# A change to a kernel

A Trainium2 kernel in Tile. Each change is traced through the code before it is run; then its result is given, and at the end why.

## The inputs

The reference program's inputs, by name, type and shape:

~~~text
L0_attn_x: float32 [1, 2048, 512]
L0_attn_ln1_g: float32 [512]
L0_attn_ln1_b: float32 [512]
L0_attn_ln2_g: float32 [512]
L0_attn_ln2_b: float32 [512]
L0_attn_tm_decay: float32 [512]
L0_attn_tm_first: float32 [512]
L0_attn_tm_mk: float32 [1, 1, 512]
L0_attn_tm_mv: float32 [1, 1, 512]
L0_attn_tm_mr: float32 [1, 1, 512]
L0_attn_Wk: float32 [512, 512]
L0_attn_Wv: float32 [512, 512]
L0_attn_Wr: float32 [512, 512]
L0_attn_Wo: float32 [512, 512]
L0_attn_cm_mk: float32 [1, 1, 512]
L0_attn_cm_mr: float32 [1, 1, 512]
L0_attn_Wkey: float32 [2048, 512]
L0_attn_Wval: float32 [512, 2048]
L0_attn_Wcr: float32 [512, 512]
L0_ffn_w_gate_up: float32 [4096, 512]
L0_ffn_w_down: float32 [512, 2048]
~~~

## The kernel

This version passes the check below.

~~~python
from collections import deque
from contextlib import ExitStack
import concourse.bass as bass
import concourse.tile as tile
from concourse import mybir
from concourse._compat import with_exitstack
from concourse.masks import make_identity
F32 = mybir.dt.float32
AF = mybir.ActivationFunctionType
ALU = mybir.AluOpType
I32 = mybir.dt.int32
SYNC = mybir.DependencyInfo(mybir.DependencyClass.Sync, mybir.DependencyReason.SCHED_ONLY)
P = 128
H = 512
NC = H // P
TB = 512
NT = TB // P
HB = TB // 2
EPS = 1e-5
PLAIN = 2
WAIT = 5
STEP = 1.72
SHARE = 0.88
WARM = 44
PP0 = -1e38
LN1G, LN1B, LN2G, LN2B, FIRST, MK, MV, MR, CK, CR = range(10)
NVEC = 10
WK, WV, WR, WO, WCR = range(5)
WKEY = 5
WVAL = 9
WG = 13
WU = 17
NW = 21
A11, A12, A22, A21, S1, S2, S3, S4 = range(8)
B11, B12, B21, B22, T1, T2, T4 = range(7)
T3 = B12
@with_exitstack
def rwkv_ffn_kernel(
    ctx: ExitStack,
    tc: tile.TileContext,
    x: bass.AP,
    vecs: bass.AP,
    w: bass.AP,
    wd: bass.AP,
    out: bass.AP,
):
    nc = tc.nc
    ntok = x.shape[0]
    NB = ntok // TB
    x_t = x.rearrange("(b t p) h -> b p t h", t=NT, p=P)
    out_t = out.rearrange("(b t p) h -> b p t h", t=NT, p=P)
    const = ctx.enter_context(tc.tile_pool(name="const", bufs=1))
    wring = ctx.enter_context(tc.tile_pool(name="wring", bufs=12))
    tokp = ctx.enter_context(tc.tile_pool(name="tokp", bufs=5))
    opp = ctx.enter_context(tc.tile_pool(name="opp", bufs=3))
    up = ctx.enter_context(tc.tile_pool(name="up", bufs=6))
    small = ctx.enter_context(tc.tile_pool(name="small", bufs=3))
    ps = ctx.enter_context(tc.tile_pool(name="ps", bufs=8, space=bass.MemoryType.PSUM))
    dram = ctx.enter_context(tc.tile_pool(name="dram", bufs=1, space=bass.MemoryType.DRAM))
    mixes = ctx.enter_context(ExitStack())
    htp = mixes.enter_context(tc.tile_pool(name="htp", bufs=2))
    prep = mixes.enter_context(tc.tile_pool(name="prep", bufs=6))
    pools = {"q": mixes.enter_context(tc.tile_pool(name="qp", bufs=30))}
    def q_tile(name):
        return pools["q"].tile([P, 2, HB], F32, tag="q", name=name)
    def u_tile(name):
        return up.tile([P, 2, HB], F32, tag="u", name=name)
    def tok_tile(name):
        return tokp.tile([P, NT, H], F32, tag="tok", name=name)
    def bank():
        return ps.tile([P, 2, HB], F32, tag="ps", name="ps")
    def scratch(name, n):
        return [
            dram.tile([P, 2 * HB], F32, tag=f"{name}_{k}", name=f"{name}_{k}") for k in range(n)
        ]
    def flat(t):
        return t.rearrange("p a b -> p (a b)")
    def parts(n):
        return [flat(w[n, k]) for k in range(4)]
    sums, sources = {}, {}
    for n in range(NW):
        sources[n], sums[n] = parts(n), scratch(f"sum{n}", 4)
    for k in range(4):
        sources["d", k] = [wd[q, k] for q in range(4)]
        sums["d", k] = scratch(f"d{k}", 4)
    for q in (A11, A12, A22, S1, S2, S3, S4):
        sources["dd", q] = [wd[q, k] if q < 4 else sums["d", k][q - 4] for k in range(4)]
        sums["dd", q] = scratch(f"dd{q}", 4)
    latest = []
    def paced(load):
        if latest:
            tc.add_manual_dep(load.ins, latest[0], SYNC, reason="pace")
    def raw_quarters(n, eng):
        raw = []
        for k in range(4):
            t = wring.tile([P, 2, HB], F32, tag="w", name="w")
            eng.dma_start(t, w[n, k])
            raw.append(t)
        return raw
    def prepare(n, own):
        raw = []
        for k in range(4):
            t = prep.tile([P, 2, HB], F32, tag="raw", name="raw") if own else q_tile("q")
            paced(nc.gpsimd.dma_start(flat(t), sources[n][k]))
            raw.append(t)
        yield 1
        a11, a12, a22, a21 = raw
        for k, o, i0, i1, op in (
            (0, a22, a21, a22, ALU.add),
            (2, a21, a11, a21, ALU.subtract),
            (1, a11, a22, a11, ALU.subtract),
            (3, a12, a12, a11, ALU.subtract),
        ):
            tt(o, i0, i1, op)
            nc.gpsimd.dma_start(sums[n][k], flat(o))
            yield
    def ring(src):
        t = wring.tile([P, 2, HB], F32, tag="w", name="w")
        nc.sync.dma_start(flat(t), src)
        return t
    def weight(n, q):
        if q >= 4:
            need_sums(n)
            return ring(sums[n][q - 4])
        return ring(sources[n][q])
    def down_weight(q, k):
        if k >= 4:
            need_sums(("dd", q))
            src = sums["dd", q][k - 4]
        elif q >= 4:
            need_sums(("d", k))
            src = sums["d", k][q - 4]
        else:
            src = wd[q, k]
        return ring(src).rearrange("p a (h c) -> p (a h) c", c=P)
    def load_x(b, queues=None):
        t = tok_tile("x")
        for k in range(NT):
            eng = queues[k] if queues else nc.sync
            paced(eng.dma_start(t[:, k, :], x_t[b][:, k, :]))
        return t
    spent = [0.0]
    slack = [0.0]
    put_off = deque()
    hot = deque()
    background = deque()
    def cost(n, fixed=0.135, per=0.00107):
        spent[0] += max(0.17, fixed + per * n)
    def later(fn, ticks=1):
        put_off.append([ticks - 1, fn])
    def flush_one():
        put_off.popleft()[1]()
    def flush():
        while put_off:
            flush_one()
    def step(item, wait):
        try:
            r = next(item[1])
        except StopIteration:
            item[4].remove(item)
            finished.add(item[2])
            return True
        return True if wait or r is None else None
    def run_one(wait):
        blocked = False
        for item in list(hot)[:1] + list(background)[:3]:
            ready = item[0]
            if ready is not None and not item[3]:
                if blocked or not ready():
                    blocked = True
                    continue
                item[3] = True
            if step(item, wait):
                return True
        assert not wait
        return False
    finished = set()
    preps = deque()
    credit = [0.0, 0.0]
    def prep_one():
        item = preps[0]
        if item[1] > 0:
            return False
        try:
            if next(item[2]) is not None:
                item[1] = WAIT
        except StopIteration:
            preps.popleft()
            finished.add(("sums", item[0]))
            if len(preps) > 1 and item[3] > 1:
                begin(preps[1])
            elif preps:
                begin(preps[0])
        return True
    def begin(item):
        if not item[4]:
            item[4] = True
            next(item[2])
            item[1] = WAIT
    def prepare_all(ns, own, depth):
        empty = not preps
        for n in ns:
            preps.append([n, 0, prepare(n, own), depth, False])
        if empty:
            for item in list(preps)[:depth]:
                begin(item)
    def need_sums(n):
        while ("sums", n) not in finished:
            begin(preps[0])
            preps[0][1] = 0
            prep_one()
    def due():
        for item in put_off:
            item[0] -= 1
        while put_off and put_off[0][0] < 0:
            put_off.popleft()[1]()
    def tick(length=STEP):
        for item in preps:
            item[1] -= 1
        slack[0] = max(min(slack[0] + SHARE * length - spent[0], 2.5), -2.5)
        spent[0] = 0.0
        credit[0] = min(credit[0] + credit[1], 2.0)
        while slack[0] > 0 and (hot or background or preps):
            go = False
            if preps and credit[0] >= 1 and prep_one():
                credit[0] -= 1
                go = True
            elif hot or background:
                go = run_one(False)
            slack[0] -= spent[0]
            spent[0] = 0.0
            if not go:
                break
    def push(name, gen, ready=None):
        background.append([ready, gen, name, False, background])
    def urgent(name, gen):
        hot.append([None, gen, name, False, hot])
    def need(name):
        while name not in finished:
            run_one(True)
        slack[0] = min(slack[0], 0.0)
        spent[0] = 0.0
    xin = {0: load_x(0, (nc.sync, nc.scalar, nc.sync, nc.scalar))}
    vec = const.tile([P, NVEC, NC], F32, name="vec")
    nc.scalar.dma_start(vec, vecs)
    first = {WK: raw_quarters(WK, nc.sync)}
    first[WR] = raw_quarters(WR, nc.scalar)
    first[WV] = raw_quarters(WV, nc.sync)
    ident = const.tile([P, P], F32, name="ident")
    make_identity(nc, ident)
    warm = const.tile([P, 1], F32, name="warm")
    nc.vector.memset(warm, 0.0)
    nc.scalar.activation(warm, warm, AF.Exp)
    pt = ps.tile([P, 2, HB], F32, tag="ps", name="warm")
    for _ in range(WARM):
        nc.tensor.transpose(pt[:, 0, 0:P], ident, ident)
    onem = const.tile([P, 5, NC], F32, name="onem")
    nfirst = const.tile([P, NC], F32, name="nfirst")
    def constants():
        nc.vector.tensor_scalar(onem, vec[:, MK : CR + 1, :], -1.0, 1.0, ALU.mult, ALU.add)
        nc.vector.tensor_scalar(nfirst, vec[:, FIRST, :], -1.0, PP0, ALU.mult, ALU.add)
    carry = {}
    for s in "ab":
        carry[s] = const.tile([P, NC, 1], F32, name=f"carry_{s}")
        nc.vector.memset(carry[s], 0.0)
    def vcol(row, c):
        return vec[:, row, c : c + 1]
    def size(ap):
        n = 1
        for d in ap.shape[1:]:
            n *= d
        return n
    def tt(out, a, b, op):
        nc.vector.tensor_tensor(out, a, b, op)
        cost(size(out))
    def ts(out, *args):
        nc.vector.tensor_scalar(out, *args)
        cost(size(out), 0.1, 0.00085)
    def stt(out, *args):
        nc.vector.scalar_tensor_tensor(out, *args)
        cost(size(out))
    def moments(src, mv):
        for t in range(src.shape[1]):
            st = small.tile([P, 6], F32, tag="st", name="st")
            nc.vector.bn_stats(st, src[:, t, :])
            nc.vector.bn_aggr(mv[:, t, :], st)
            cost(512)
            cost(0)
            yield
    def rsqrt(v, y, n):
        a = small.tile([P, n], F32, tag=f"a{n}", name="a")
        yi = y.bitcast(I32)
        ts(yi, v.bitcast(I32), 1, None, ALU.logical_shift_right)
        ts(yi, yi, -1.0, float(0x5F3759DF), ALU.mult, ALU.add)
        yield
        for _ in range(3):
            stt(a, y, -0.5, y, ALU.mult, ALU.mult)
            tt(a, a, v, ALU.mult)
            stt(y, a, 1.5, y, ALU.add, ALU.mult)
            yield
    def scaled(src, dst, mv, rstd):
        for t in range(NT):
            ts(
                dst[:, t, :],
                src[:, t, :],
                mv[:, t, 0:1],
                rstd[:, t : t + 1],
                ALU.subtract,
                ALU.mult,
            )
            yield
    def transposed(h, evacuate):
        for c in range(NC):
            pt = bank()
            flat = pt.rearrange("p a b -> p (a b)")
            for t in range(NT):
                nc.tensor.transpose(
                    flat[:, t * P : (t + 1) * P], h[:, t, c * P : (c + 1) * P], ident
                )
            evacuate(c, flat)
            spent[0] += 0.4
            yield
    def shifted_norm(s, h, hT, g, b):
        nc.vector.tensor_copy(hT[:, :, 0:1], carry[s])
        cost(0)
        def evacuate(c, pt):
            nc.scalar.activation(
                hT[:, c, 1:], pt, AF.Identity, bias=vcol(b, c), scale=vcol(g, c)
            )
        yield from transposed(h, evacuate)
        yield 1
        nc.vector.tensor_copy(carry[s], hT[:, :, TB : TB + 1])
        cost(0)
    def sums_of(B):
        for o, i0, i1 in (T1, B12, B11), (T2, B22, T1), (T4, B21, T2), (T3, B22, B12):
            tt(B[o], B[i0], B[i1], ALU.subtract)
            yield
    live_ops = [0]
    def op_free():
        return live_ops[0] < 3
    def op_tile(name):
        assert op_free(), name
        live_ops[0] += 1
        m = opp.tile([P, 7, 2, HB], F32, tag="op", name=name)
        return m, {k: m[:, k] for k in range(7)}
    def op_done():
        live_ops[0] -= 1
    def mix(key, hT, row, plain=False):
        m, B = op_tile("mix")
        B["key"] = key
        ops[key] = B
        def dst(c):
            k = c // 2
            return m[:, 2 * k : 2 * k + 2, c % 2, :]
        def shifted(c):
            nc.scalar.activation(
                dst(c),
                hT[:, c, 0:TB].rearrange("p (j t) -> p j t", j=2),
                AF.Copy,
                scale=onem[:, row - MK, c : c + 1],
            )
        def mixed(c):
            stt(
                dst(c),
                hT[:, c, 1:].rearrange("p (j t) -> p j t", j=2),
                vcol(row, c),
                dst(c),
                ALU.mult,
                ALU.add,
            )
        shifted(0)
        shifted(1)
        yield 1
        for c in range(NC):
            mixed(c)
            if c + 2 < NC:
                shifted(c + 2)
            yield
        finished.add(B["key"])
        if not plain:
            yield from sums_of(B)
    held = []
    def release():
        while held:
            pop_held()
    def pop_held():
        if held:
            length, step = held.pop(0)
            step()
            tick(length)
    def unit(weights, Bs, sink, by_token, done=None, free=None, loose=False):
        acc, tmp = {}, {}
        last = len(weights) - 1
        def product(z, a, b, first, between=None):
            if first:
                acc[z] = bank()
            pz = acc[z]
            wt = [weight(n, a) for n in weights]
            for g, wg in enumerate(wt):
                act = Bs[g][b]
                for m in range(2):
                    for k in range(2):
                        lo = slice(m * P, (m + 1) * P)
                        lhsT = act[:, k, lo] if by_token else wg[:, k, lo]
                        rhs = wg[:, k, :] if by_token else act[:, k, :]
                        mm = nc.tensor.matmul(
                            pz[:, m, :],
                            lhsT=lhsT,
                            rhs=rhs,
                            start=first and g == 0 and m == 0 and k == 0,
                            stop=g == last and k == 1,
                            skip_group_check=True,
                        )
                latest[:] = [mm.ins.name]
                due()
                if g < last:
                    tick()
                    if between is not None and g > 0:
                        between()
        def snapshot(name):
            tmp[name] = u_tile(name)
            nc.scalar.copy(tmp[name], acc["z"])
        def add(z, name):
            tt(tmp[name], acc[z], tmp[name], ALU.add)
        def step1():
            product("z", A11, B11, True, pop_held)
            snapshot("s1")
        def step2():
            product("v", A12, B21, True)
            add("v", "s1")
            sink(0, 0, tmp["s1"])
        def step3():
            product("z", S2, T2, False)
            snapshot("u2")
        def step4():
            product("x", S4, B22, True)
        def step5():
            product("z", S1, T1, False)
            snapshot("u4")
            def rest():
                add("x", "u4b")
                sink(0, 1, tmp["u4b"])
            def both():
                tt(tmp["u2"], tmp["u2"], tmp["u4"], ALU.subtract)
                if loose:
                    tmp["u4c"] = u_tile("u4c")
                    nc.vector.tensor_copy(tmp["u4c"], tmp["u4"])
                    cost(2 * HB)
                tmp["u4b"] = tmp["u4"]
                rest()
            later(both, 1)
        def step6():
            if loose:
                product("y", S3, T3, True)
                add("y", "u4c")
                sink(1, 1, tmp["u4c"])
                return
            product("z", S3, T3, False)
            sink(1, 1, acc["z"])
        def step7():
            if loose:
                tt(tmp["u2"], tmp["u2"], tmp["u4c"], ALU.add)
            product("z", A22, T4, loose)
            add("z", "u2")
            sink(1, 0, tmp["u2"])
            if free is not None:
                free()
            if done is not None:
                later(done, 2)
        order = (step1, step2, None, step3, step4, None, step5)
        if last > 0:
            order = (step1, step4, step3, step2, step5)
        for s in order:
            if s is None:
                pop_held()
            else:
                s()
                tick()
        held.extend(((STEP, step6), (STEP, step7)))
        if loose:
            release()
            flush()
    def plain_unit(n, B, sink, by_token, done=None, free=None, halfway=None):
        wq = first.pop(n, None) or raw_quarters(n, nc.sync)
        acc = {}
        quads = [(i, j) for i in range(2) for j in range(2)]
        if halfway:
            order = [(kc, [(i, j)]) for j in range(2) for kc in range(NC) for i in range(2)]
        else:
            order = [(kc, [q]) for q in quads for kc in range(NC)]
        for at, (kc, qs) in enumerate(order):
            kb, k = divmod(kc, 2)
            if halfway and at == 2 * NC - 2:
                halfway()
            for i, j in qs:
                if kc == 0:
                    acc[i, j] = bank()
                act = B[(B11, B12, B21, B22)[2 * kb + j]]
                wg = wq[(A11, A12, A21, A22)[2 * i + kb]]
                for m in range(2):
                    lo = slice(m * P, (m + 1) * P)
                    mm = nc.tensor.matmul(
                        acc[i, j][:, m, :],
                        lhsT=act[:, k, lo] if by_token else wg[:, k, lo],
                        rhs=wg[:, k, :] if by_token else act[:, k, :],
                        start=kc == 0 and m == 0,
                        stop=kc == NC - 1,
                        skip_group_check=True,
                    )
                latest[:] = [mm.ins.name]
                if kc % 2 == 1:
                    due()
                if kc == NC - 1:
                    sink(i, j, acc[i, j])
                if kc % 2 == 1:
                    tick()
        if free is not None:
            free()
        if done is not None:
            later(done, 2)
    class Lazy:
        def __init__(self, key, plain=False):
            self.key = key
            self.sums = () if plain else (T1, T2, T3, T4)
        def __getitem__(self, b):
            while self.key not in ops:
                assert put_off, self.key
                flush()
            if b in self.sums:
                while (*self.key, "t") not in finished:
                    run_one(True)
            return ops[self.key][b]
    def product_of(b, n, name, sink, by_token, done=None, free=op_done):
        if (b, name) not in ops:
            flush()
        plain = b < PLAIN and n <= WO
        B = Lazy((b, name), plain)
        if name != "g":
            need((b, name))
        if plain:
            plain_unit(
                n, B, sink, by_token, done, free, second_half if (b, name) == (0, "k") else None
            )
        else:
            unit([n], [B], sink, by_token, done, free)
    x1s, ops, hTs = {}, {}, {}
    def residual(b, xb, cols):
        x1 = tok_tile("x1")
        x1s[b] = x1
        for t, (mean, scale) in enumerate(cols):
            shift = small.tile([P, 1], F32, tag="shift", name="shift")
            stt(shift, mean, -1.0, scale, ALU.mult, ALU.mult)
            nc.scalar.activation(x1[:, t, :], xb[:, t, :], AF.Identity, bias=shift, scale=scale)
            spent[0] += 0.4
            yield
    def affine(var, mv):
        n = mv.shape[1]
        ts(var[:, :n], mv[:, :, 1], EPS, None, ALU.add)
        ts(var[:, n : 2 * n], mv[:, :, 1], 1.0 + EPS, EPS * EPS, ALU.mult, ALU.add)
    def time_norm(b):
        xb = xin.pop(b)
        mv = small.tile([P, NT, 2], F32, tag="mv", name="mv")
        yield from moments(xb, mv)
        var = small.tile([P, 2 * NT], F32, tag="var2", name="var2")
        affine(var, mv)
        two = small.tile([P, 2 * NT], F32, tag="two", name="two")
        yield from rsqrt(var, two, 2 * NT)
        rstd, both = two[:, :NT], two[:, NT:]
        h = tok_tile("h")
        yield from scaled(xb, h, mv, both)
        hT = htp.tile([P, NC, TB + 1], F32, tag="hT", name="hT_a")
        hTs[b, "a"] = hT
        tails[b] = residual(b, xb, [(mv[:, t, 0:1], rstd[:, t : t + 1]) for t in range(NT)])
        yield 1
        yield from shifted_norm("a", h, hT, LN1G, LN1B)
    def first_block():
        xb = xin.pop(0)
        hT = htp.tile([P, NC, TB + 1], F32, tag="hT", name="hT_a")
        hTs[0, "a"] = hT
        h = tok_tile("h")
        m, B = op_tile("mix")
        ops[0, "k"] = B
        finished.add((0, "k"))
        mhalf = const.tile([P, 4], F32, name="mhalf")
        nc.vector.memset(mhalf, -0.5)
        cols = []
        def normed(j):
            mv = small.tile([P, 2, 2], F32, tag="mv", name="mv")
            yield from moments(xb[:, 2 * j : 2 * j + 2, :], mv)
            var = small.tile([P, 4], F32, tag="var2", name="var2")
            affine(var, mv)
            two = small.tile([P, 4], F32, tag="two", name="two")
            nc.gpsimd.tensor_tensor(two, var, mhalf, ALU.pow)
            yield
            for t in range(2):
                cols.append((mv[:, t, 0:1], two[:, t : t + 1]))
                ts(
                    h[:, 2 * j + t, :],
                    xb[:, 2 * j + t, :],
                    mv[:, t, 0:1],
                    two[:, 2 + t : 3 + t],
                    ALU.subtract,
                    ALU.mult,
                )
                yield
        def mixed(j, other):
            at = slice(j * HB, (j + 1) * HB)
            by_one = slice(j * HB + 1, (j + 1) * HB + 1)
            for c in range(NC):
                pt = bank()
                for t in range(2):
                    nc.tensor.transpose(
                        pt[:, 0, t * P : (t + 1) * P],
                        h[:, 2 * j + t, c * P : (c + 1) * P],
                        ident,
                    )
                nc.scalar.activation(
                    hT[:, c, by_one],
                    pt[:, 0, :],
                    AF.Identity,
                    bias=vcol(LN1B, c),
                    scale=vcol(LN1G, c),
                )
                d = m[:, 2 * (c // 2) + j, c % 2, :]
                nc.scalar.activation(d, hT[:, c, at], AF.Copy, scale=onem[:, 0, c : c + 1])
                stt(d, hT[:, c, by_one], vcol(MK, c), d, ALU.mult, ALU.add)
                next(other, None)
        one, two = normed(0), normed(1)
        for _ in range(3):
            next(one)
        next(two)
        for _ in one:
            pass
        constants()
        nc.vector.tensor_copy(hT[:, :, 0:1], carry["a"])
        next(two)
        next(two)
        mixed(0, two)
        for _ in two:
            pass
        def second():
            mixed(1, iter(()))
            tails[0] = residual(0, xb, cols)
            nc.vector.tensor_copy(carry["a"], hT[:, :, TB : TB + 1])
            finished.add("norm0")
            slack[0] = spent[0] = 0.0
        return second
    tails = {}
    def push_residual(b):
        def run():
            yield from tails.pop(b)
        push(("x1", b), run(), lambda: f"norm{b}" in finished)
    def time_mix(b, name):
        row = {"k": MK, "r": MR, "v": MV}[name]
        yield from mix((b, name), hTs[b, "a"], row, b < PLAIN)
    def push_mix(b, name, gen):
        norm = f"normb{b}" if name in ("cr", "ck") else f"norm{b}"
        push((b, name, "t"), gen, lambda: norm in finished and op_free())
    qs = {}
    def k_unit(b):
        q = qs[b] = {}
        def sink(i, j, c):
            r = q_tile("r")
            for o in range(2):
                n = 2 * i + o
                nc.scalar.activation(
                    r[:, o, :], c[:, o, :], AF.Relu, bias=nfirst[:, n : n + 1], scale=-1.0
                )
            e = q_tile("e")
            q[i, j] = e
            nc.scalar.activation(e, r, AF.Exp, scale=-1.0)
            nc.scalar.activation(r, r, AF.Exp)
            later(lambda: stt(e, e, 0.5, r, ALU.mult, ALU.mult), 2)
        product_of(b, WK, "k", sink, False)
    def r_unit(b):
        q = qs[b]
        def sink(i, j, c):
            sg = q_tile("sg")
            nc.scalar.activation(sg, c, AF.Tanh, scale=0.5)
            later(lambda: stt(q[i, j], sg, 1.0, q[i, j], ALU.add, ALU.mult), 1)
        product_of(b, WR, "r", sink, False)
    def hidden_sums(key, q, plain=False):
        B = {B11: q[0, 0], B12: q[0, 1], B21: q[1, 0], B22: q[1, 1]}
        ops[key] = B
        if not plain:
            for t in (T1, T2, T4):
                B[t] = q_tile("t")
            urgent((*key, "t"), sums_of(B))
    def v_unit(b):
        q = qs[b]
        def sink(i, j, c):
            tt(q[i, j], c, q[i, j], ALU.mult)
        def done():
            hidden_sums((b, "g"), q, b < PLAIN)
        product_of(b, WV, "v", sink, False, done)
    def block_view(t, i, j):
        return t[:, 2 * j : 2 * j + 2, i * HB : (i + 1) * HB]
    def out_unit(b):
        need(("x1", b))
        def sink(i, j, c):
            v = block_view(x1s[b], i, j)
            tt(v, c, v, ALU.add)
        product_of(b, WO, "g", sink, True, free=None)
    gates = {}
    def channel_norm(b):
        x1 = x1s[b]
        mv = small.tile([P, NT, 2], F32, tag="mv", name="mv")
        yield from moments(x1, mv)
        var = small.tile([P, NT], F32, tag="var", name="var")
        ts(var, mv[:, :, 1], EPS, None, ALU.add)
        rstd = small.tile([P, NT], F32, tag="rstd", name="rstd")
        yield from rsqrt(var, rstd, NT)
        h = tok_tile("h")
        yield from scaled(x1, h, mv, rstd)
        hT = htp.tile([P, NC, TB + 1], F32, tag="hT", name="hT_b")
        hTs[b, "b"] = hT
        yield 1
        yield from shifted_norm("b", h, hT, LN2G, LN2B)
    def channel_mix(b, name):
        yield from mix((b, name), hTs[b, "b"], {"cr": CR, "ck": CK}[name])
    def gate_unit(b):
        def sink(i, j, c):
            s = q_tile("sr")
            nc.scalar.activation(s, c, AF.Tanh, scale=0.5)
            gates[b, i, j] = s
        product_of(b, WCR, "cr", sink, True)
    def up_unit(b, g):
        s = {}
        def sink(i, j, c):
            t = q_tile("s")
            nc.scalar.activation(t, c, AF.Silu)
            s[i, j] = t
        unit(
            [WKEY + g],
            [Lazy((b, "ck"))],
            sink,
            False,
            lambda: hidden_sums((b, g), s),
            op_done if g == 3 else None,
        )
    resid = [dram.tile([P, NT, H], F32, tag=f"res{b}", name=f"res{b}") for b in range(NB)]
    def down_unit(b):
        def sink(i, j, c):
            s = gates.pop((b, i, j))
            stt(s, s, 1.0, c, ALU.add, ALU.mult)
            v = block_view(x1s[b], i, j)
            stt(v, s, 0.5, v, ALU.mult, ALU.add)
        def done():
            nc.sync.dma_start(resid[b], x1s.pop(b))
        unit(
            [WVAL + g for g in range(4)],
            [Lazy((b, g)) for g in range(4)],
            sink,
            True,
            done,
            loose=b == NB - 1,
        )
    rs = {}
    loads = {}
    def load_resid(b):
        r = tok_tile("resid")
        paced(nc.sync.dma_start(r, resid[b]))
        loads[b] = r, load_x(b)
    def ffn_in(b):
        r, xr = loads.pop(b)
        for t in range(NT):
            tt(r[:, t, :], r[:, t, :], xr[:, t, :], ALU.add)
            yield
        rs[b] = r
        mv = small.tile([P, NT, 2], F32, tag="mv", name="mv")
        yield from moments(r, mv)
        var = small.tile([P, NT], F32, tag="var", name="var")
        ts(var, mv[:, :, 1], EPS, None, ALU.add)
        rstd = small.tile([P, NT], F32, tag="rstd", name="rstd")
        yield from rsqrt(var, rstd, NT)
        z = tok_tile("z")
        yield from scaled(r, z, mv, rstd)
        m, B = op_tile("zT")
        ops[b, "z"] = B
        yield 1
        def evacuate(c, pt):
            k = c // 2
            nc.scalar.copy(
                m[:, 2 * k : 2 * k + 2, c % 2, :], pt.rearrange("p (j t) -> p j t", j=2)
            )
        yield from transposed(z, evacuate)
        finished.add((b, "z"))
        yield 1
        yield from sums_of(B)
    gated = {}
    def ffn_gate(b, g):
        s = gated[b, g] = {}
        def sink(i, j, c):
            t = q_tile("s")
            nc.scalar.activation(t, c, AF.Silu)
            s[i, j] = t
        unit([WG + g], [Lazy((b, "z"))], sink, False)
    def ffn_up(b, g):
        s = gated.pop((b, g))
        hid = hidden.setdefault(b, {})
        def sink(i, j, c):
            q = (B11, B12, B21, B22)[2 * i + j]
            if q not in hid:
                hid[q] = hidden_tile()
            tt(hid[q][:, g], c, s[i, j], ALU.mult)
            if g == 3:
                made.add((b, q))
                if q in (B11, B22):
                    quarter_sums(b, 0 if q == B11 else 1)
        def done():
            if g == 0:
                for t in (T1, T2, T4):
                    hid[t] = hidden_tile()
            urgent((b, "f", g), sums_of({t: hid[t][:, g] for t in hid}))
            if g == 3:
                made.update((b, t) for t in (T1, T2, T4, "T3"))
        unit([WU + g], [Lazy((b, "z"))], sink, False, done, op_done if g == 3 else None)
    hidden, made, asked = {}, set(), set()
    room = {}
    DOWN = ((A11, B11), (S4, B22), (S2, T2), (A12, B21), (S1, T1), (S3, T3), (A22, T4))
    def hidden_tile():
        return room["hidden"].tile([P, 4, 2, HB], F32, tag="hid", name="hid")
    def last_room():
        room["hidden"] = ctx.enter_context(tc.tile_pool(name="hidden", bufs=7))
        pools["q"] = ctx.enter_context(tc.tile_pool(name="fq", bufs=15))
        more = ctx.enter_context(tc.tile_pool(name="more", bufs=1))
        m, _ = op_tile("quads")
        tiles = [m[:, k] for k in range(7)]
        tiles.append(more.tile([P, 2, HB], F32, name="quad"))
        tiles = [t.rearrange("p a (h c) -> p (a h) c", c=P) for t in tiles]
        room["sets"] = tiles[:4], tiles[4:]
    def quarters(t):
        return {2 * k + m: t[:, :, k, m * P : (m + 1) * P] for k in range(2) for m in range(2)}
    def quarter_operand(b, n):
        x = quarters(hidden[b][DOWN[n][1]])
        new = room["sets"][n % 2]
        x[T1], x[T2], x[T4] = new[:3]
        x["T3"] = new[3] if n < 2 else x[B12]
        return x
    def quarter_sums(b, n):
        x = quarter_operand(b, n)
        asked.add((b, n))
        def run():
            for o, i0, i1 in (T1, B12, B11), (T2, B22, T1), (T4, B21, T2), ("T3", B22, B12):
                tt(x[o], x[i0], x[i1], ALU.subtract)
                yield
        urgent((b, "quarters", n), run())
    def down_product(b, sink, final):
        base = {}
        def summed(n, r):
            def add(o, i, j=None):
                tt(base[o], base[i], r if j is None else base[j], ALU.add)
            if n == 0:
                base["p1"] = r
            elif n == 1:
                base["p3"] = r
            elif n == 2:
                base["u2"] = r
                add("u2", "u2", "p1")
            elif n == 3:
                add("p1", "p1")
                sink(0, 0, base["p1"])
            elif n == 4:
                base["u4"] = r
                add("u4", "u4", "u2")
                add("p3", "p3", "u4")
                sink(0, 1, base["p3"])
            elif n == 5:
                add("u4", "u4")
                sink(1, 1, base["u4"])
                add("u2", "u2")
                if final:
                    sink(1, 0, base["u2"])
            elif final:
                sink(1, 0, r, True)
            else:
                add("u2", "u2")
                sink(1, 0, base["u2"])
        def steps(n):
            a, t = DOWN[n]
            st = {}
            x = quarter_operand(b, n)
            def product(dst, q, k, first):
                if k in (T1, T2, T4, "T3"):
                    while (b, n) not in asked:
                        flush_one()
                    while (b, "quarters", n) not in finished:
                        run_one(True)
                wt = down_weight(a, q)
                for g in range(4):
                    mm = nc.tensor.matmul(
                        dst,
                        lhsT=x[k][:, g, :],
                        rhs=wt[:, g, :],
                        start=first and g == 0,
                        stop=g == 3,
                        skip_group_check=True,
                    )
                latest[:] = [mm.ins.name]
                due()
            def keep(n, m):
                nc.scalar.copy(st["r"][:, m, n * P : (n + 1) * P], st["z"])
            def first():
                st["r"] = u_tile("r")
                st["z"] = flat(bank())[:, :P]
                product(st["z"], A11, B11, True)
                keep(0, 0)
            def second():
                st["y"] = flat(bank())[:, : 2 * P].rearrange("p (m c) -> p m c", m=2)
                product(st["y"][:, 0, :], A12, B21, True)
            def third():
                product(st["z"], S2, T2, False)
                keep(1, 0)
            def fourth():
                product(st["y"][:, 1, :], S4, B22, True)
            def fifth():
                product(st["z"], S1, T1, False)
                keep(0, 1)
                def rest():
                    r = st["r"]
                    tt(r[:, 0, P:], r[:, 0, P:], r[:, 1, :P], ALU.subtract)
                    tt(r[:, :, :P], st["y"], r[:, :, :P], ALU.add)
                later(rest, 1)
            def sixth():
                product(st["z"], S3, "T3", False)
                keep(1, 1)
            def seventh():
                product(st["z"], A22, T4, False)
                r = st["r"]
                tt(r[:, 0, P:], st["z"], r[:, 0, P:], ALU.add)
                if n + 2 < 7:
                    quarter_sums(b, n + 2)
                summed(n, r)
            return first, second, third, fourth, fifth, sixth, seventh
        half = STEP / 2
        for n in range(7):
            t = DOWN[n][1]
            while (b, t if t != T3 else "T3") not in made:
                flush_one()
            one = steps(n)
            one[0]()
            tick(half)
            pop_held()
            one[1]()
            tick(half)
            pop_held()
            for k in range(2, 5):
                one[k]()
                tick(half)
            held.extend((half, k) for k in one[5:])
    def ffn_down(b):
        final = b == NB - 1
        def sink(i, j, c, last=False):
            v = block_view(rs[b], i, j)
            tt(v, c, v, ALU.add)
            if final and (i, j) == (1, 0) and not last:
                return
            eng = nc.sync if final else nc.gpsimd
            eng.dma_start(
                out_t[b][:, 2 * j : 2 * j + 2, i * HB : (i + 1) * HB],
                rs[b][:, 2 * j : 2 * j + 2, i * HB : (i + 1) * HB],
            )
        down_product(b, sink, final)
    early = [WCR] + [WKEY + g for g in range(4)] + [WVAL + g for g in range(4)]
    late = [n + g for g in range(4) for n in (WG, WU)] + [("dd", A11)]
    late += [("d", k) for k in range(4)] + [("dd", q) for q in (S4, S2, A12, S1, S3, A22)]
    ctx.enter_context(
        tc.manual_schedule(
            engines={mybir.EngineType.PE, mybir.EngineType.DVE, mybir.EngineType.Activation}
        )
    )
    second_half = first_block()
    for n in "rv":
        push_mix(0, n, time_mix(0, n))
    push_residual(0)
    credit[1] = 0.5
    k_unit(0)
    prepare_all(early, False, 2)
    xin[1] = load_x(1)
    push("norm1", time_norm(1))
    for n in "krv":
        push_mix(1, n, time_mix(1, n))
    push_residual(1)
    r_unit(0)
    v_unit(0)
    k_unit(1)
    out_unit(0)
    push("normb0", channel_norm(0))
    push_mix(0, "cr", channel_mix(0, "cr"))
    push_mix(0, "ck", channel_mix(0, "ck"))
    r_unit(1)
    v_unit(1)
    prepare_all([WK, WR, WV, WO] + late, True, 1)
    for b in range(NB):
        nxt = b + 2 < NB
        if nxt:
            xin[b + 2] = load_x(b + 2)
        if b == NB - 1:
            load_resid(0)
        gate_unit(b)
        if b + 1 < NB:
            out_unit(b + 1)
        need((b, "ck"))
        if nxt:
            push(f"norm{b + 2}", time_norm(b + 2))
        for g in range(4):
            up_unit(b, g)
            if b == 1 and g == 0:
                credit[1] = 0.55
            if g == 0:
                if nxt:
                    push_mix(b + 2, "k", time_mix(b + 2, "k"))
                    push_residual(b + 2)
                    push_mix(b + 2, "r", time_mix(b + 2, "r"))
                if b + 1 < NB:
                    push(f"normb{b + 1}", channel_norm(b + 1))
                if nxt:
                    push_mix(b + 2, "v", time_mix(b + 2, "v"))
                if b + 1 < NB:
                    push_mix(b + 1, "cr", channel_mix(b + 1, "cr"))
                    push_mix(b + 1, "ck", channel_mix(b + 1, "ck"))
        if b == NB - 1:
            push((0, "z", "t"), ffn_in(0), op_free)
        down_unit(b)
        if nxt:
            for n, u in (("k", k_unit), ("r", r_unit), ("v", v_unit)):
                u(b + 2)
    while preps:
        need_sums(preps[-1][0])
    mixes.close()
    last_room()
    for b in range(NB):
        for g in range(4):
            if b == 0 or g > 0:
                need((b, "z"))
                ffn_gate(b, g)
            if g == 0 and b + 1 < NB:
                load_resid(b + 1)
            ffn_up(b, g)
            if g == 1 and b + 1 < NB:
                push((b + 1, "z", "t"), ffn_in(b + 1), op_free)
        if b + 1 < NB:
            need((b + 1, "z"))
            ffn_gate(b + 1, 0)
        ffn_down(b)
    release()
    flush()
def _layout(inputs):
    import numpy as np
    def get(name):
        return np.asarray(inputs["L0_" + name])
    x = np.ascontiguousarray(get("attn_x").reshape(-1, H))
    names = ["ln1_g", "ln1_b", "ln2_g", "ln2_b", "tm_first", "tm_mk", "tm_mv", "tm_mr", "cm_mk", "cm_mr"]
    vecs = np.stack([get("attn_" + n).reshape(NC, P).T for n in names], axis=1)
    gu = get("ffn_w_gate_up")
    half = gu.shape[0] // 2
    gate, up = gu[:half], gu[half:]
    key, val, down = get("attn_Wkey"), get("attn_Wval"), get("ffn_w_down")
    blocks = [get("attn_" + n) for n in ("Wk", "Wv", "Wr", "Wo", "Wcr")]
    blocks += [key[j * H : (j + 1) * H] for j in range(4)]
    blocks += [val[:, j * H : (j + 1) * H] for j in range(4)]
    blocks += [gate[j * H : (j + 1) * H] for j in range(4)]
    blocks += [up[j * H : (j + 1) * H] for j in range(4)]
    def quarter(m, i, j):
        q = m[i * HB : (i + 1) * HB, j * HB : (j + 1) * HB]
        return q.T.reshape(2, P, HB).transpose(1, 0, 2)
    w = np.stack(
        [
            np.stack([quarter(m, i, j) for i, j in ((0, 0), (0, 1), (1, 1), (1, 0))])
            for m in blocks
        ]
    )
    def quarter_quarter(i, j, m, k):
        at = slice(i * HB + m * P, i * HB + (m + 1) * P)
        lo = j * HB + k * P
        q = [down[at, g * H + lo : g * H + lo + P].T for g in range(4)]
        return np.stack(q, axis=1).reshape(P, 4 * P)
    places = ((0, 0), (0, 1), (1, 1), (1, 0))
    wd = np.stack(
        [np.stack([quarter_quarter(i, j, m, k) for m, k in places]) for i, j in places]
    )
    return {
        "x": x,
        "vecs": np.ascontiguousarray(vecs),
        "w": np.ascontiguousarray(w),
        "wd": np.ascontiguousarray(wd),
    }
def kernel(**inputs):
    import concourse.bacc as bacc
    from concourse.bass_utils import run_bass_kernel_spmd
    shape = tuple(inputs["L0_attn_x"].shape)
    nc = bacc.Bacc("TRN2", target_bir_lowering=False, num_devices=1)
    arrays, args = {}, []
    for name, a in _layout(inputs).items():
        arrays[f"in_{name}"] = a
        args.append(
            nc.dram_tensor(f"in_{name}", a.shape, mybir.dt.from_np(a.dtype), kind="ExternalInput").ap()
        )
    o = nc.dram_tensor("out_0", arrays["in_x"].shape, F32, kind="ExternalOutput").ap()
    with tile.TileContext(nc) as tc:
        rwkv_ffn_kernel(tc, *args, o)
    r = run_bass_kernel_spmd(nc, [arrays], core_ids=[0])
    return r.results[0]["out_0"].reshape(shape)
~~~

## The check

Each version is built for the chip and then run in the instruction-level simulator with its race detector on. The run must end, and the outputs must be finite and agree with the reference within bounds. A version can fail by a data race, a semaphore race, a deadlock, NaN or inf, wrong values, a read of memory that it has not written, or a refusal by the build. The simulator fills memory that was never written with NaN and refuses most reads of bytes that still belong to an earlier tile. Tile gives a tile its slot at its first write; tiles of one tag take their slots in the order in which the code first writes them, while other ready work may be reordered; a deadlock over slots is found when the kernel is built. The race detector takes semaphore waits and drains, with what follows from them, as order. Queue order serves between TensorE's matmuls and transposes, except in the row-tile case below; on another engine it does not order a compute instruction's write after an earlier compute instruction's read, whatever the distance. It also counts as data races, when nothing orders them, two engines on one PSUM bank and 32-partition quadrant, reads included; two matmuls from different row tiles of one tiling mode into one bank and quadrant; and two Pool instructions in which different Q7 cores both read or both write the same 16 partitions, the cores being counted from each operand's start partition. A wait on an engine's compute instruction covers its earlier compute instructions. Most reads of SBUF or PSUM bytes last written under another tensor's name are refused, padding included.

## Change 1, to the kernel above

~~~diff
--- before.py
+++ after.py
@@ -97,23 +97,26 @@
             eng.dma_start(t, w[n, k])
             raw.append(t)
         return raw
-    def prepare(n, own):
-        raw = []
-        for k in range(4):
-            t = prep.tile([P, 2, HB], F32, tag="raw", name="raw") if own else q_tile("q")
-            paced(nc.gpsimd.dma_start(flat(t), sources[n][k]))
-            raw.append(t)
+    def prepare(n):
+        a11, a12, a22, a21 = sources[n]
+        t1, t2 = prep_tile(), prep_tile()
+        for t, src in (t1, a21), (t2, a22):
+            paced(nc.gpsimd.dma_start(t, src))
         yield 1
-        a11, a12, a22, a21 = raw
-        for k, o, i0, i1, op in (
-            (0, a22, a21, a22, ALU.add),
-            (2, a21, a11, a21, ALU.subtract),
-            (1, a11, a22, a11, ALU.subtract),
-            (3, a12, a12, a11, ALU.subtract),
-        ):
-            tt(o, i0, i1, op)
-            nc.gpsimd.dma_start(sums[n][k], flat(o))
+        for t in t1, t2:
+            nc.scalar.activation(t, t, AF.Copy, scale=-1.0)
             yield
+        def add(t, src, k):
+            nc.gpsimd.dma_start(t, src, accum_op=ALU.add)
+            yield
+            nc.gpsimd.dma_start(sums[n][k], t)
+            yield
+        yield from add(t2, t1, 0)
+        yield from add(t1, a11, 2)
+        yield from add(t2, a11, 1)
+        yield from add(t2, a12, 3)
+    def prep_tile():
+        return prep.tile([P, 2 * HB], F32, tag="raw", name="raw")
     def ring(src):
         t = wring.tile([P, 2, HB], F32, tag="w", name="w")
         nc.sync.dma_start(flat(t), src)
@@ -197,10 +200,10 @@
             item[4] = True
             next(item[2])
             item[1] = WAIT
-    def prepare_all(ns, own, depth):
+    def prepare_all(ns, depth):
         empty = not preps
         for n in ns:
-            preps.append([n, 0, prepare(n, own), depth, False])
+            preps.append([n, 0, prepare(n), depth, False])
         if empty:
             for item in list(preps)[:depth]:
                 begin(item)
@@ -331,10 +334,17 @@
         yield 1
         nc.vector.tensor_copy(carry[s], hT[:, :, TB : TB + 1])
         cost(0)
+    def sums_in(B, t3):
+        tt(B[T1], B[B11], B[B12], ALU.subtract)
+        yield
+        stt(B[T2], B[B22], -1.0, B[T1], ALU.mult, ALU.subtract)
+        yield
+        tt(B[T4], B[B21], B[T2], ALU.add)
+        yield
+        tt(B[t3], B[B22], B[B12], ALU.subtract)
+        yield
     def sums_of(B):
-        for o, i0, i1 in (T1, B12, B11), (T2, B22, T1), (T4, B21, T2), (T3, B22, B12):
-            tt(B[o], B[i0], B[i1], ALU.subtract)
-            yield
+        yield from sums_in(B, T3)
     live_ops = [0]
     def op_free():
         return live_ops[0] < 3
@@ -841,9 +851,7 @@
         x = quarter_operand(b, n)
         asked.add((b, n))
         def run():
-            for o, i0, i1 in (T1, B12, B11), (T2, B22, T1), (T4, B21, T2), ("T3", B22, B12):
-                tt(x[o], x[i0], x[i1], ALU.subtract)
-                yield
+            yield from sums_in(x, "T3")
         urgent((b, "quarters", n), run())
     def down_product(b, sink, final):
         base = {}
@@ -975,7 +983,7 @@
     push_residual(0)
     credit[1] = 0.5
     k_unit(0)
-    prepare_all(early, False, 2)
+    prepare_all(early, 2)
     xin[1] = load_x(1)
     push("norm1", time_norm(1))
     for n in "krv":
@@ -990,7 +998,7 @@
     push_mix(0, "ck", channel_mix(0, "ck"))
     r_unit(1)
     v_unit(1)
-    prepare_all([WK, WR, WV, WO] + late, True, 1)
+    prepare_all([WK, WR, WV, WO] + late, 2)
     for b in range(NB):
         nxt = b + 2 < NB
         if nxt:
~~~

### Trace

1. The diff, hunk by hunk:
   - `prepare(n)`: two `raw` tiles of [128, 512] instead of four. ACT negates them, then Pool-queue DMAs with `accum_op=ALU.add` form the four sums, each stored to `sums[n][k]`.
   - `prep_tile()`: new helper, pool `prep`, tag `raw`, 6 slots.
   - `prepare_all(ns, depth)`: `own` is dropped, so the early items no longer use `q` tiles.
   - `sums_in(B, t3)`: new signs for T1 and T2. `sums_of` and `quarter_sums` call it.
   - Calls: `prepare_all(early, 2)` keeps depth 2. `prepare_all([WK, WR, WV, WO] + late, 2)` goes from depth 1 to depth 2.

2. Signs of the weight sums. The old code gave S1 = a21+a22, S3 = a11-a21, S2 = S1-a11, S4 = a12-S2. In the new code t1 = -a21 and t2 = -a22. `add(t2, t1, 0)` makes t2 = -S1. `add(t1, a11, 2)` makes t1 = a11-a21 = S3. `add(t2, a11, 1)` makes t2 = a11-S1 = -S2. `add(t2, a12, 3)` makes t2 = a12-S2 = S4. So slots 0 and 1 are stored negated, slots 2 and 3 unchanged.

3. Signs of the activation sums. T1 is now B11-B12, the old one negated. `stt(B[T2], B[B22], -1.0, B[T1], ALU.mult, ALU.subtract)` is -B22-T1', which is -(B22-T1), the old T2 negated. T4 = B21+T2' = B21-T2, unchanged. T3 = B22-B12, unchanged. The products pair S1 with T1 and S2 with T2, so both minus signs cancel; S3·T3, S4·B22 and A22·T4 keep their values. The arithmetic agrees with the old one.

4. Does it also hold in the two-level down product? `("d", k)` stores negated outer S1 and S2, while `hidden[b][T1]` and `hidden[b][T2]` come negated from `sums_of`. The inner level `("dd", q)` negates its own S1 and S2, and `quarter_sums` negates the matching inner T1 and T2. The keys of `x` are 0 to 3 for B11..B22, then T1, T2, T4 and "T3", all present. For n ≥ 2, `x["T3"]` is `x[B12]`, and its write is the last of the four, after T1 has read B12. The signs hold here too.

5. Is the accumulating DMA legal? Per the Trainium skill's page "DMA: Bandwidth & Descriptors", accumulation during a DMA is SWDGE only, issued from GpSimd; `nc.gpsimd.dma_start(t, src, accum_op=ALU.add)` is that. All operands are fp32, [128, 512] on both sides, so there is no cast. No destination element is named twice. That page also warns that an accumulate beside another access to the same bytes loses a write unless the earlier DMA's semaphore is waited for. Here each accumulate into t2 follows a write of t2 (ACT, then an accumulate) and, from the second on, a store that reads t2. All of these are accesses to the tile, which Tile orders with semaphores (WAW and WAR). `add(t2, t1, 0)` reads t1, and `add(t1, a11, 2)` writes it afterwards: WAR on the same tracked tile.

6. Slots of `raw`: each item takes 2, and two items open at once take 4 of 6. The negations sit in ACT's queue and wait on loads issued earlier, paced behind `latest[0]`, a matmul already emitted. No cycle back to a later ACT instruction appears. The early items also fit, since `prep` opens at the start and closes only after `while preps: need_sums(...)`.

7. Depth 2 for the late list. Question: may item i+1 begin before item i has stored its sums? `prep_one` on StopIteration does `preps.popleft()`, then `if len(preps) > 1 and item[3] > 1: begin(preps[1])`. `begin` runs `next(item[2])`, which emits
   `for t, src in (t1, a21), (t2, a22): paced(nc.gpsimd.dma_start(t, src))`.
   So the loads of preps[1] are emitted while preps[0] has only had its own loads emitted. That is harmless where the sources are kernel inputs: WK, WR, WV, WO, the WG/WU items, `("dd", A11)` and `("d", 0..3)` all read `w` or `wd`.

8. Next in the list after `("d", 3)` is `("dd", S4)`. Its sources are `wd[q, k] if q < 4 else sums["d", k][q - 4] for k in range(4)`. With S4 = 7 they are `sums["d",0][3]`, `sums["d",1][3]`, `sums["d",2][3]`, `sums["d",3][3]`. Unpacking `a11, a12, a22, a21 = sources[n]` gives a21 = `sums["d",3][3]` and a22 = `sums["d",2][3]`.

9. The trips by hand:
   - `("d",1)` finishes; preps[0] = `("d",2)`, and preps[1] = `("d",3)` begins, reading `wd[3,3]` and `wd[2,3]`. Fine.
   - `("d",2)` runs to its end; its last store is `sums["d",2][3]`. It is popped; preps[0] = `("d",3)`, preps[1] = `("dd",S4)`, which begins now.
   - That begin emits t1 <- `sums["d",3][3]`. `("d",3)` has only loaded its inputs. Its store of index 3 comes from `add(t2, a12, 3)`, nine yields and two negations later.
   
   The read of `sums["d",3][3]` precedes its only write in program order, so Tile by itself adds no dependency that makes the load wait for it. The DRAM tile has its own tag `d3_3`, and nothing else ever wrote it under that name.

10. Does anything close this? `need_sums` could finish `("d",3)` earlier, but it drains through the same `prep_one`, so popping `("d",2)` still begins `("dd",S4)` first. The chain from the early list uses depth 2 as well, so whether `preps` was empty at the second `prepare_all` makes no difference. With the old depth 1, the branch `elif preps: begin(preps[0])` began `("dd",S4)` only after all of `("d",3)` had been emitted. The late items S2, S1, S3 and so on come after `("d",3)` has finished and are safe.

11. Weighing: signs, accumulate legality, slots and WAR edges close. The remaining fault is certain on every schedule: the first load of `("dd", S4)` reads a DRAM tile that has not been written. It should show as a read of never-written memory, possibly already when Tile meets a tile read before its first write; NaN in the outputs is what would follow if the read were let through. The forecast is a failure by an unwritten read.

Verdict before the run: it reads memory that it has not written, or goes out of bounds (chance of passing: 4 in 100).

### Result

The version produced NaN or inf.

~~~text
NonfiniteError: d3_3_186 has 65536 nan elements, 100%
~~~

## Trying a fix

Steps 8 and 9 found it: `d3_3_186` is `sums["d",3][3]`, and its 65536 NaN elements are the whole 128 by 512 tile. A repair must start that load after its store; moving `("dd", A12)`, which reads only `wd`, between them keeps depth 2.

~~~diff
--- before.py
+++ after.py
@@ -972,5 +972,5 @@
     early = [WCR] + [WKEY + g for g in range(4)] + [WVAL + g for g in range(4)]
     late = [n + g for g in range(4) for n in (WG, WU)] + [("dd", A11)]
-    late += [("d", k) for k in range(4)] + [("dd", q) for q in (S4, S2, A12, S1, S3, A22)]
+    late += [("d", k) for k in range(4)] + [("dd", q) for q in (A12, S4, S2, S1, S3, A22)]
     ctx.enter_context(
         tc.manual_schedule(
~~~

Popping `("d", 2)` now begins `("dd", A12)`, whose four sources are `wd`. `("dd", S4)` begins only when `("d", 3)` is popped, after its last store is emitted, so Tile can order the load behind it. The drain before `mixes.close()` finishes every item whatever the order. Slots stay at 4 of 6. A small risk is a second fault in the accumulates or the signs, hidden by the NaN. Chance of passing: 88 in 100.

The patched version passed the check.

The pass confirms that `("dd", A12)` between `("d", 3)` and `("dd", S4)` cures the fault; the patched version was not run on a chip. Depth 2, the accumulating DMAs and the new signs all stay, and only the list order is given up. The safety rests on that order: a test in `prep_one` that an item's sources are finished before `begin(preps[1])` would hold for any order in which each item's sources stand before it in the list. No run tested the sign and accumulate hunks alone.

## Why change 1 failed

In straight code, program order decides what a load waits for: Tile by itself orders a read behind a write only if the write was emitted first. The rule comes from the code and the check. In the original kernel depth 1 protected these lines, through `elif preps: begin(preps[0])`. By the code a chip would be harmed too: the load would fetch leftover DRAM bytes into the S4 sums (not run).

The trace in hindsight. The forecast of a read of unwritten memory was right, and steps 8 and 9 decided it. Step 11 left open whether the build would refuse the read: it did not, and the fault appeared as NaN in the simulator. The patched version leaves the negated signs and accumulating DMAs of steps 2 to 5 as they are and passes, which agrees with those steps in the simulator; it settles nothing about the chip.

To carry over. When a prefetch depth over a work list is raised, check each item's sources against the stores of items still in progress, above all where a later item reads an earlier one's DRAM scratch.
